# Double-buffering the K/V product buffer in the linear-attention pipeline, with a new layout of the shared SBUF ring

A Trainium2 kernel in raw Bass, reviewed for correctness before it was run.

## The reference

~~~python
import numpy as np
import jax
import jax.numpy as jnp
def _softmax(x, axis=-1):
    return jax.nn.softmax(x, axis=axis)
def _gelu(x):
    return jax.nn.gelu(x, approximate=True)
def _silu(x):
    return jax.nn.silu(x)
def _sigmoid(x):
    return jax.nn.sigmoid(x)
def _layernorm(x, axis=-1, eps=1e-05):
    m = jnp.mean(x, axis=axis, keepdims=True)
    v = jnp.var(x, axis=axis, keepdims=True)
    return (x - m) / jnp.sqrt(v + eps)
def _scatter_add(tgt, idx, src, axis=0):
    return tgt.at[idx].add(src)
def _segment_sum(src, seg, n):
    return jax.ops.segment_sum(src, seg, n)
kernel_name = 'mk_seq_postln_d2_jaxref_r4_618889'
def setup_inputs(seed: int=0):
    np.random.seed(seed)
    _w = jnp.asarray
    def _L0_attn_setup():
        import jax, jax.numpy as jnp
        import numpy as np
        DIM = 256
        HEADS = 16
        DIM_HEAD = 64
        WS = 128
        LOOK_B = 1
        LOOK_F = 1
        SCALE = 8.0
        PAD_VALUE = -1
        NEG = -jnp.finfo(jnp.float32).max
        def l2norm(x):
            n = jnp.linalg.norm(x, axis=-1, keepdims=True)
            return x / jnp.maximum(n, 1e-12)
        def rotate_half(x):
            x1, x2 = jnp.split(x, 2, axis=-1)
            return jnp.concatenate([-x2, x1], axis=-1)
        def look_around(x, pad_value):
            pad_width = [(0, 0)] * x.ndim
            pad_width[1] = (LOOK_B, LOOK_F)
            xp = jnp.pad(x, pad_width, constant_values=pad_value)
            w = x.shape[1]
            return jnp.concatenate([xp[:, i:i + w] for i in range(LOOK_B + LOOK_F + 1)], axis=2)
        key = jax.random.key(seed)
        k1, k2, k3 = jax.random.split(key, 3)
        b, n = (2, 2048)
        return {'x': jax.random.normal(k1, (b, n, DIM), dtype=jnp.float32), 'w_qkv': jax.random.normal(k2, (DIM, 3 * HEADS * DIM_HEAD), dtype=jnp.float32) * DIM ** (-0.5), 'w_out': jax.random.normal(k3, (HEADS * DIM_HEAD, DIM), dtype=jnp.float32) * (HEADS * DIM_HEAD) ** (-0.5), 'q_scale': jnp.ones((DIM_HEAD,), dtype=jnp.float32), 'k_scale': jnp.ones((DIM_HEAD,), dtype=jnp.float32)}
    _L0_attn_in = _L0_attn_setup()
    def _L0_ffn_setup():
        import jax, jax.numpy as jnp
        import numpy as np
        EPS = 1e-05
        key = jax.random.key(seed)
        kx, kw, kb = jax.random.split(key, 3)
        B, S, K, N = (8, 2048, 256, 256)
        x = jax.random.normal(kx, (B, S, K), dtype=jnp.float32)
        W = jax.random.normal(kw, (N, K), dtype=jnp.float32) * 0.02
        weight_scale = jnp.maximum(jnp.max(jnp.abs(W), axis=1, keepdims=True) / 127.0, EPS)
        weight_int8 = jnp.clip(jnp.round(W / weight_scale), -128, 127).astype(jnp.int8)
        bias = jax.random.normal(kb, (N,), dtype=jnp.float32) * 0.01
        return {'x': x, 'weight_int8': weight_int8, 'weight_scale': weight_scale, 'bias': bias}
    _L0_ffn_in = _L0_ffn_setup()
    def _L1_attn_setup():
        import jax, jax.numpy as jnp
        import numpy as np
        B, S, IN_DIM = (8, 1024, 256)
        H, D = (16, 64)
        OUT_DIM = 256
        EPS = 1e-06
        HI = jax.lax.Precision.HIGHEST
        def _feature_map(t):
            return jax.nn.elu(t) + 1.0
        key = jax.random.key(seed)
        ks = jax.random.split(key, 9)
        sx = 1.0 / np.sqrt(IN_DIM)
        so = 1.0 / np.sqrt(H * D)
        return {'x': jax.random.normal(ks[0], (B, S, IN_DIM), jnp.float32), 'wq': jax.random.normal(ks[1], (IN_DIM, H, D), jnp.float32) * sx, 'bq': jnp.zeros((H, D), jnp.float32), 'wk': jax.random.normal(ks[2], (IN_DIM, H, D), jnp.float32) * sx, 'bk': jnp.zeros((H, D), jnp.float32), 'wv': jax.random.normal(ks[3], (IN_DIM, H, D), jnp.float32) * sx, 'bv': jnp.zeros((H, D), jnp.float32), 'wo': jax.random.normal(ks[4], (H, D, OUT_DIM), jnp.float32) * so, 'bo': jnp.zeros((OUT_DIM,), jnp.float32)}
    _L1_attn_in = _L1_attn_setup()
    def _L1_ffn_setup():
        import jax, jax.numpy as jnp
        import numpy as np
        def _bitlinear(x, w_latent):
            scale = jax.lax.stop_gradient(jnp.clip(jnp.mean(jnp.abs(w_latent), axis=1, keepdims=True), 1e-05, None))
            tern = jnp.clip(jnp.round(w_latent / scale), -1.0, 1.0)
            w = w_latent + jax.lax.stop_gradient(tern - w_latent)
            return x @ (w * scale).T
        key = jax.random.key(seed)
        ks = jax.random.split(key, 6)
        dim, hidden, rank = (256, 1024, 16)
        B, S = (4, 1024)
        x = jax.random.normal(ks[0], (B, S, dim), dtype=jnp.float32)
        w_fc = 0.02 * jax.random.normal(ks[1], (hidden, dim), dtype=jnp.float32)
        w_proj = 0.02 * jax.random.normal(ks[2], (dim, hidden), dtype=jnp.float32)
        u = 0.02 * jax.random.normal(ks[3], (hidden, rank), dtype=jnp.float32)
        v = 0.02 * jax.random.normal(ks[4], (rank, dim), dtype=jnp.float32)
        fast_b = jax.random.normal(ks[5], (rank, rank), dtype=jnp.float32)
        gate = jnp.float32(0.05)
        return {'x': x, 'fast_b': fast_b, 'w_fc': w_fc, 'w_proj': w_proj, 'u': u, 'v': v, 'gate': gate}
    _L1_ffn_in = _L1_ffn_setup()
    _d = {'L0_attn_x': _L0_attn_in['x'], 'L0_attn_w_qkv': _L0_attn_in['w_qkv'], 'L0_attn_w_out': _L0_attn_in['w_out'], 'L0_attn_q_scale': _L0_attn_in['q_scale'], 'L0_attn_k_scale': _L0_attn_in['k_scale'], 'L0_ffn_weight_int8': _L0_ffn_in['weight_int8'], 'L0_ffn_weight_scale': _L0_ffn_in['weight_scale'], 'L0_ffn_bias': _L0_ffn_in['bias'], 'L1_attn_wq': _L1_attn_in['wq'], 'L1_attn_bq': _L1_attn_in['bq'], 'L1_attn_wk': _L1_attn_in['wk'], 'L1_attn_bk': _L1_attn_in['bk'], 'L1_attn_wv': _L1_attn_in['wv'], 'L1_attn_bv': _L1_attn_in['bv'], 'L1_attn_wo': _L1_attn_in['wo'], 'L1_attn_bo': _L1_attn_in['bo'], 'L1_ffn_fast_b': _L1_ffn_in['fast_b'], 'L1_ffn_w_fc': _L1_ffn_in['w_fc'], 'L1_ffn_w_proj': _L1_ffn_in['w_proj'], 'L1_ffn_u': _L1_ffn_in['u'], 'L1_ffn_v': _L1_ffn_in['v'], 'L1_ffn_gate': _L1_ffn_in['gate']}
    _x0 = _d['L0_attn_x']
    _d['L0_attn_x'] = jax.random.normal(jax.random.fold_in(jax.random.key(seed), 1), (16, 512, 256), dtype=_x0.dtype)
    del _x0
    return _d
def reference(L0_attn_x, L0_attn_w_qkv, L0_attn_w_out, L0_attn_q_scale, L0_attn_k_scale, L0_ffn_weight_int8, L0_ffn_weight_scale, L0_ffn_bias, L1_attn_wq, L1_attn_bq, L1_attn_wk, L1_attn_bk, L1_attn_wv, L1_attn_bv, L1_attn_wo, L1_attn_bo, L1_ffn_fast_b, L1_ffn_w_fc, L1_ffn_w_proj, L1_ffn_u, L1_ffn_v, L1_ffn_gate):
    def _L0_attn_ref(x, w_qkv, w_out, q_scale, k_scale):
        import jax, jax.numpy as jnp
        import numpy as np
        DIM = 256
        HEADS = 16
        DIM_HEAD = 64
        WS = 128
        LOOK_B = 1
        LOOK_F = 1
        SCALE = 8.0
        PAD_VALUE = -1
        NEG = -jnp.finfo(jnp.float32).max
        def l2norm(x):
            n = jnp.linalg.norm(x, axis=-1, keepdims=True)
            return x / jnp.maximum(n, 1e-12)
        def rotate_half(x):
            x1, x2 = jnp.split(x, 2, axis=-1)
            return jnp.concatenate([-x2, x1], axis=-1)
        def look_around(x, pad_value):
            pad_width = [(0, 0)] * x.ndim
            pad_width[1] = (LOOK_B, LOOK_F)
            xp = jnp.pad(x, pad_width, constant_values=pad_value)
            w = x.shape[1]
            return jnp.concatenate([xp[:, i:i + w] for i in range(LOOK_B + LOOK_F + 1)], axis=2)
        b, n, _ = x.shape
        inner = HEADS * DIM_HEAD
        qkv = x @ w_qkv
        q, k, v = jnp.split(qkv, 3, axis=-1)
        def to_heads(t):
            return t.reshape(b, n, HEADS, DIM_HEAD).transpose(0, 2, 1, 3)
        q, k, v = map(to_heads, (q, k, v))
        q = l2norm(q) * q_scale
        k = l2norm(k) * k_scale
        B = b * HEADS
        q, k, v = (t.reshape(B, n, DIM_HEAD) for t in (q, k, v))
        w = n // WS
        bq = q.reshape(B, w, WS, DIM_HEAD) * SCALE
        bk = look_around(k.reshape(B, w, WS, DIM_HEAD), float(PAD_VALUE))
        bv = look_around(v.reshape(B, w, WS, DIM_HEAD), float(PAD_VALUE))
        seq3 = WS * (LOOK_B + 1 + LOOK_F)
        inv_freq = 1.0 / 10000.0 ** (jnp.arange(0, DIM_HEAD, 2, dtype=jnp.float32) / DIM_HEAD)
        t_pos = jnp.arange(seq3, dtype=jnp.float32)
        freqs = t_pos[:, None] * inv_freq[None, :]
        freqs = jnp.concatenate([freqs, freqs], axis=-1)
        qf = freqs[-WS:]
        bq = bq * jnp.cos(qf) + rotate_half(bq) * jnp.sin(qf)
        bk = bk * jnp.cos(freqs) + rotate_half(bk) * jnp.sin(freqs)
        seq = jnp.arange(n, dtype=jnp.int32)
        b_t = seq.reshape(1, w, WS)
        bk_t = look_around(b_t, PAD_VALUE)
        bq_t = b_t[..., :, None]
        bq_k = bk_t[..., None, :]
        pad_mask = bq_k == PAD_VALUE
        window_mask = (bq_k - WS * LOOK_F > bq_t) | (bq_t > bq_k + WS * LOOK_B) | pad_mask
        sim = jnp.einsum('bwid,bwjd->bwij', bq, bk)
        sim = jnp.where(window_mask, NEG, sim)
        attn = jax.nn.softmax(sim, axis=-1)
        out = jnp.einsum('bwij,bwjd->bwid', attn, bv)
        out = out.reshape(b, HEADS, n, DIM_HEAD).transpose(0, 2, 1, 3).reshape(b, n, inner)
        return out @ w_out
    def _L0_ffn_ref(x, weight_int8, weight_scale, bias):
        import jax, jax.numpy as jnp
        import numpy as np
        EPS = 1e-05
        B, S, K = x.shape
        x2 = x.reshape(-1, K)
        x_scale = jnp.maximum(jnp.abs(x2).max() / 127.0, EPS)
        x_int8 = jnp.clip(jnp.round(x2 / x_scale), -128, 127).astype(jnp.int8)
        acc_i32 = jax.lax.dot_general(x_int8, weight_int8.T, dimension_numbers=(((1,), (0,)), ((), ())), preferred_element_type=jnp.int32)
        out = acc_i32.astype(jnp.float32) * x_scale * weight_scale.T
        out = out + bias
        return out.reshape(B, S, -1)
    def _L1_attn_ref(x, wq, bq, wk, bk, wv, bv, wo, bo):
        import jax, jax.numpy as jnp
        import numpy as np
        B, S, IN_DIM = (8, 1024, 256)
        H, D = (16, 64)
        OUT_DIM = 256
        EPS = 1e-06
        HI = jax.lax.Precision.HIGHEST
        def _feature_map(t):
            return jax.nn.elu(t) + 1.0
        q = jnp.einsum('bsi,ihd->bshd', x, wq) + bq
        k = jnp.einsum('bsi,ihd->bshd', x, wk) + bk
        v = jnp.einsum('bsi,ihd->bshd', x, wv) + bv
        Q = _feature_map(q)
        K = _feature_map(k)
        KV = jnp.einsum('bshd,bshd->bhd', K, v, precision=HI)
        Ksum = jnp.sum(K, axis=1)
        Z = 1.0 / (Q * Ksum[:, None, :, :] + EPS)
        attn = Q * KV[:, None, :, :] * Z
        out = jnp.einsum('bshd,hdo->bso', attn, wo) + bo
        return jax.nn.gelu(out)
    def _L1_ffn_ref(x, fast_b, w_fc, w_proj, u, v, gate):
        import jax, jax.numpy as jnp
        import numpy as np
        def _bitlinear(x, w_latent):
            scale = jax.lax.stop_gradient(jnp.clip(jnp.mean(jnp.abs(w_latent), axis=1, keepdims=True), 1e-05, None))
            tern = jnp.clip(jnp.round(w_latent / scale), -1.0, 1.0)
            w = w_latent + jax.lax.stop_gradient(tern - w_latent)
            return x @ (w * scale).T
        h = _bitlinear(x, w_fc) + gate * (x @ v.T @ fast_b.T @ u.T)
        r = jnp.maximum(h, 0.0)
        return _bitlinear(r * r, w_proj)
    x = L0_attn_x
    x = _layernorm(x + _L0_attn_ref(x, L0_attn_w_qkv, L0_attn_w_out, L0_attn_q_scale, L0_attn_k_scale), axis=-1)
    x = _layernorm(x + _L0_ffn_ref(x, L0_ffn_weight_int8, L0_ffn_weight_scale, L0_ffn_bias), axis=-1)
    x = _layernorm(x + _L1_attn_ref(x, L1_attn_wq, L1_attn_bq, L1_attn_wk, L1_attn_bk, L1_attn_wv, L1_attn_bv, L1_attn_wo, L1_attn_bo), axis=-1)
    x = _layernorm(x + _L1_ffn_ref(x, L1_ffn_fast_b, L1_ffn_w_fc, L1_ffn_w_proj, L1_ffn_u, L1_ffn_v, L1_ffn_gate), axis=-1)
    return x
_drawn_inputs = setup_inputs
def setup_inputs(seed=0):
    import zlib
    import numpy as np
    out = dict(_drawn_inputs(seed))
    spreads = {'L0_attn_q_scale': (1.0, 0.589),
     'L0_attn_k_scale': (1.0, 0.584),
     'L1_attn_bq': (0.0, 2.0),
     'L1_attn_bk': (0.0, 2.0),
     'L1_attn_bv': (0.0, 0.1),
     'L1_attn_bo': (0.0, 0.1)}
    factors = {'L0_ffn_bias': 5.145,
     'L1_attn_wq': 35.928,
     'L1_ffn_fast_b': 8.0,
     'L1_ffn_u': 8.0,
     'L1_ffn_v': 8.0}
    for name, (base, spread) in spreads.items():
        noise = np.random.default_rng([zlib.crc32(name.encode()), seed]).standard_normal(out[name].shape)
        drawn = base * np.exp(spread * noise) if base else spread * noise
        out[name] = jnp.asarray(drawn.astype(out[name].dtype))
    for name, factor in factors.items():
        out[name] = (out[name] * factor).astype(out[name].dtype)
    return out
~~~

## The kernel before

This version failed with a data race:

~~~text
RaceCondition: Single-core race (core 0)
WRITE(b_ring) without proper synchronization with prior op WRITE(b_ring) which is DVE instruction #4880, but this WRITE is only synchronized with DVE instructions through #4879.
Prior Instruction I-16248 : DVE TensorScalarPtr wait:S[lay_v_pe]>=1 out=[dt.float32@b_ring_set+6144:[[8192, 128], [1, 512]], dt.float32@b_kv_set:[[8, 128], [1, 1]]] in=[dt.float32@b_ring_set+6144:[[8192, 128], [1, 512]], 1, dt.float32@v_up_set:[[512, 128], [1, 512]]] op0=AluOpType.mult reverse0=False op1=AluOpType.mult reverse1=False apply_transpose=False is_tensor_scalar_addr=False is_scalar_tensor_tensor=True is_tensor_tensor_scan=False negate_second_output=False  update:S[lay_v_dve]++1
Current Instruction I-16250 : DVE TensorScalarPtr wait:S[lay_ke_act]>=2 out=[dt.float32@b_ring_set+6144:[[8192, 128], [1, 512]], dt.float32@b_su_set+1:[[16, 128], [1, 1]]] in=[dt.float32@k_set:[[512, 128], [1, 512]], dt.float32@b_one_bk_set+1:[[8, 128], [1, 1]], dt.float32@b_ring_set+5120:[[8192, 128], [1, 512]]] op0=AluOpType.add reverse0=False op1=AluOpType.max reverse1=False apply_transpose=False is_tensor_scalar_addr=False is_scalar_tensor_tensor=True is_tensor_tensor_scan=False negate_second_output=False  update:S[lay_ku_dve]++1
~~~

Parts that the change does not touch are left out, as marked.

~~~python
import itertools
import math
from contextlib import ExitStack
import numpy as np
import concourse.bass as bass
from concourse import mybir
from concourse.alu_op_type import AluOpType as ALU
F32 = mybir.dt.float32
F32R = mybir.dt.float32r
BF16 = mybir.dt.bfloat16
INT8, INT32 = (mybir.dt.int8, mybir.dt.int32)
ACT = mybir.ActivationFunctionType
AX = mybir.AxisListType
P = 128
B, S, DIM = (16, 512, 256)
TT = S // P
DC = DIM // P
HEADS, DH = (16, 64)
PAIRS = HEADS // 2
PW = 2 * DH
WS = 128
NW = S // WS
HD = HEADS * DH
HC = HD // P
HID = 1024
FC = HID // P
RANK = 16
Q_GAIN = 8.0
LN_EPS = 1e-05
NORM_FLOOR = 1e-12
SCALE_FLOOR = 1e-05
LIN_EPS = 1e-06
MASKED = 1e+30
INT_MAX, INT_MIN = (127.0, -128.0)
ROUND = 1.5 * 2.0 ** 23
GELU_C, GELU_A = (math.sqrt(2.0 / math.pi), 0.044715)
def semaphores(nc, prefix, *names):
    return {name: nc.alloc_semaphore(f"{prefix}_{name}") for name in names}
# ... lines 39 to 44 left out
class Norm:
# ... lines 46 to 54 left out
    def stats(self, e, unit, rows, tiles=range(TT)):
# ... lines 56 to 58 left out
        if tiles[-1] == TT - 1:
# ... lines 60 to 66 left out
            if due(unit):
                e.wait_ge(g['shift_pool'], unit)
            e.tensor_scalar(self.minus[:, :], self.mv[:, :, 0], -1.0, None, ALU.mult)
            e.tensor_scalar(self.ve[:, :], self.mv[:, :, 1], LN_EPS, None, ALU.add).then_inc(g['var_dve'], 1)
    def rstd(self, e, unit):
        g = self.sems
# ... lines 73 to 76 left out
        e.wait_ge(g['rstd_pool'], unit + 1)
        e.tensor_tensor(self.shift[:, :], self.minus[:, :], self.rs[:, :], ALU.mult).then_inc(g['shift_pool'], 1)
    def apply(self, e, unit, rows):
        g = self.sems
# ... lines 81 to 87 left out
def setup_attention(nc, io, mem):
    s = semaphores(nc, 'set1', 'load', 'late', 'hi_act', 'zero')
    arrived = [nc.alloc_semaphore(f'set1_wqkv{c}') for c in range(DC)]
# ... lines 91 to 96 left out
    with nc.Block() as block:
# ... lines 98 to 126 left out
        def _(e):
            e.wait_ge(s['load'], 16 * len(loads))
            trig = mem['trig']
            for g, (gain, scale) in enumerate(((-Q_GAIN, mem['q_scale']), (1.0, mem['k_scale']))):
                for t in range(TT):
                    for h in range(2):
                        col = (2 * g + h) * DH
                        e.scalar_tensor_tensor(mem['cos'][:, t, col:col + DH], trig[:, t, 2 * g, :], gain,
                            scale[:, :], ALU.mult, ALU.mult)
                        swapped = scale[:, :].rearrange('p (s d) -> p s d', s=2)[:, ::-1, :]
                        e.scalar_tensor_tensor(mem['sin'][:, t, col:col + DH].rearrange('p (s d) -> p s d', s=2),
                            trig[:, t, 2 * g + 1, :].rearrange('p (s d) -> p s d', s=2), gain, swapped, ALU.mult,
                            ALU.mult)
            e.wait_ge(s['hi_act'], 2)
            low_part(e, 1)
def run_attention(nc, io, mem, psum):
    SC, TP, PJ, QK = (psum['sc'], psum['tp'], psum['pj'], psum['qk'])
    TPS = (TP, SC[0][0])
# ... lines 145 to 153 left out
    def span(w):
        lo, hi = (max(0, w - 1), min(NW - 1, w + 1))
        return lo, hi, (hi - lo + 1) * WS
    def rows(h):
# ... lines 158 to 387 left out
    def dve_rotate(e, m, t):
# ... lines 389 to 391 left out
        qk = PJ[t % 2][:, 0:2 * PW]
        e.tensor_tensor(ra[:, t % 2, :], qk, mem['cos'][:, t, :], ALU.mult)
        half = 'p (h s d) -> p h s d'
        last = e.tensor_tensor(rb[:, t % 2, :].rearrange(half, h=4, s=2),
            qk.rearrange(half, h=4, s=2)[:, :, ::-1, :], mem['sin'][:, t, :].rearrange(half, h=4, s=2), ALU.mult)
        last.then_inc(g['rot_dve'], 1)
    def dve_norms(e, m):
        e.wait_ge(g['sq_act'], TT * m + TT)
        e.tensor_reduce(ss[:, 0, :], sq[:, :, :].rearrange('p t (h d) -> p (t h) d', d=DH), AX.X,
            ALU.add).then_inc(g['raw_dve'], 1)
        e.wait_ge(g['raw_dve'], m + 1)
        e.tensor_scalar(ss[:, 1, :], ss[:, 0, :], NORM_FLOOR ** 2, None, ALU.max).then_inc(g['ss_dve'], 1)
    def dve_q_evacuate(e, m, par):
        e.wait_ge(g['qt_pe'], m + 1)
        e.tensor_copy(qT[par][:, :], QK[:, :]).then_inc(g['qt_dve'], 1)
    def dve_mask_max(e, i, par, w, h):
# ... lines 408 to 413 left out
        e.tensor_tensor_reduce(out=sm[h][w % 2][:, 0:width], in0=SC[w % 2][h][:, 0:width],
            in1=mem['mask'][:, off:off + width], scale=rn[:, par,
                4 * w + h:4 * w + h + 1], scalar=3e+38, op0=ALU.add,
            op1=ALU.min, accum_out=nm[:, w, h:h + 1]).then_inc(g['sm_dve'], 1)
    def dve_reciprocals(e, i, w):
# ... lines 419 to 424 left out
    def dve_residual(e, seq, k):
        e.wait_ge(g['op_pe'], 2 * seq + k + 1)
        if k == 0:
            e.wait_ge(g['x_keep'], 16 * (seq + 1))
            if due(seq):
                e.wait_ge(g['y_out'], 16 * seq)
        e.tensor_tensor(halves(mem['res'], k), QK[:, :], halves(mem['xres'], k), ALU.add).then_inc(g['op_dve'], 1)
    def dve_stats(e, seq, k):
        e.wait_ge(g['op_dve'], 2 * seq + k + 1)
        norm.stats(e, seq, mem['res'], (2 * k, 2 * k + 1))
    def dve_amax(e, seq, t):
# ... lines 436 to 439 left out
        slot = mem['amax'][:, col:col + 1] if isinstance(seq, int) else mem['amax'][:, bass.ds(col, 1)]
        e.tensor_reduce(slot, mem['res'][:, t, :], AX.X, ALU.max, apply_absolute_value=True)
    def dve_half(e, at):
        n, p, u, i, w = (at.pair, at.p, at.u, at.window, at.w)
# ... lines 444 to 483 left out
    def pool_rotate(e, m, par, t):
        e.wait_ge(g['rot_dve'], TT * m + t + 1)
        e.tensor_tensor(qr[par][:, t, :], ra[:, t % 2, :], rb[:, t % 2, :], ALU.add).then_inc(g['rot_pool'], 1)
    def pool_k_norm(e, m, par):
        e.wait_ge(g['rn_act'], m + 1)
# ... lines 489 to 491 left out
        e.tensor_tensor(keys, keys, factor.unsqueeze(3).to_broadcast([P, TT, 2, DH]),
            ALU.mult).then_inc(g['kn_pool'], 1)
    def pool_softmax(e, i, w):
        lo, hi, width = span(w)
        e.wait_ge(g['rc_dve'], i + 1)
        e.sem_inc(g['gate'], 1)
        for h in range(2):
            row = ex[h][w][:, 0:width]
            e.tensor_scalar(row, row, 0.0, rc[:, w, h:h + 1], ALU.add, ALU.mult).then_inc(g['exn_pool'], 1)
    def pool_half(e, at):
        n, p, u, i, w = (at.pair, at.p, at.u, at.window, at.w)
# ... lines 503 to 607 left out
def attention_memory(nc, stack, amax):
    def sb(name, shape, dt=F32):
        return stack.enter_context(nc.sbuf_tensor('a_' + name, shape, dt))
# ... lines 611 to 626 left out
def attention_psum(nc, stack):
    def ps(name):
        return stack.enter_context(nc.psum_tensor(name, [P, 512], F32))
# ... lines 630 to 632 left out
def setup_layers(nc, io, mem, psum):
# ... lines 634 to 637 left out
    WQ = 3 * DC
    arrived = [nc.alloc_semaphore(f'set2_wqkv{k}') for k in range(WQ)]
    stages = [flat(t) for t in mem['y2'] + mem['y3'][0:2]]
    groups = [(io['w_fc'], FC, DIM), (io['w_proj'], DIM // P, HID)]
    EVACS = 4
# ... lines 643 to 655 left out
    with nc.Block() as block:
# ... lines 657 to 693 left out
        def _(e):
# ... lines 695 to 700 left out
            e.partition_all_reduce(mem['top'][:, 1:2], mem['top'][:, 0:1], P,
                bass.bass_isa.ReduceOp.max).then_inc(s['amax_pool'], 1)
            for k in range(WQ):
                which, c = divmod(k, DC)
# ... lines 705 to 708 left out
        def _(e):
# ... lines 710 to 714 left out
            top = mem['top']
            e.tensor_reduce(top[:, 0:1], mem['amax'][:, :], AX.X, ALU.max).then_inc(s['top_dve'], 1)
            for group, (_, count, n) in enumerate(groups):
                e.wait_ge(s['rows'], 16 * (group + 1))
                w, dn, up = (tiles(mem[k], n) for k in ('w_rows', 'w_less', 'w_tern'))
                st = mem['wst']
                link(e.tensor_reduce(st[:, 0, 0:count], w, AX.X, ALU.add, apply_absolute_value=True))
                link(e.tensor_scalar(st[:, 1, 0:count], st[:, 0, 0:count], 1.0 / n, SCALE_FLOOR, ALU.mult, ALU.max))
                e.tensor_scalar(st[:, 2, 0:count], st[:, 1, 0:count], 0.5, None, ALU.mult)
                link(e.tensor_scalar(st[:, 3, 0:count], st[:, 1, 0:count], -0.5, None, ALU.mult))
                for c in range(count):
                    last = e.tensor_scalar(dn[:, c, :], w[:, c, :], st[:, 3, c:c + 1], None, ALU.is_lt)
# ... lines 727 to 730 left out
                if group:
                    last.then_inc(s['rounded_dve'], 1)
                    for c in range(count):
                        last = e.tensor_scalar(mem['diag'][:, c * P:(c + 1) * P], ident[:, :], st[:, 1, c:c + 1],
                            None, ALU.mult)
                    last.then_inc(s['diag_dve'], 1)
                    continue
                link(last)
                link(e.tensor_tensor(dn, up, w, ALU.subtract))
                link(e.tensor_tensor(dn, dn, w, ALU.add))
                for c in range(count):
                    last = e.tensor_scalar(up[:, c, :], dn[:, c, :], st[:, 1, c:c + 1], None, ALU.mult)
                last.then_inc(s['rounded_dve'], 1)
                e.wait_ge(s['amax_pool'], 1)
                link(e.tensor_scalar(mem['xs'][:, 0:1], top[:, 1:2], 1.0 / INT_MAX, SCALE_FLOOR, ALU.mult,
                    ALU.max))
                link(e.reciprocal(mem['xs'][:, 1:2], mem['xs'][:, 0:1]))
                e.wait_ge(s['load'], 16 * n_loads)
                e.tensor_copy(flat(mem['w8']), flat(mem['w8raw']).bitcast(INT8))
                e.tensor_copy(mem['ident16'][:, :], ident[:, :])
                for name in ('q', 'k'):
                    e.tensor_scalar(mem['nb' + name][:, :], mem['b' + name][:, :], -1.0, None, ALU.mult)
                    e.tensor_scalar(mem['one_b' + name][:, :], mem['b' + name][:, :], 1.0, None, ALU.add)
                for k in range(HID // 512):
                    e.wait_ge(s['lr_pe'], k + 1)
# ... lines 756 to 758 left out
                for i in range(DC * HID // 512):
                    c, k = divmod(i, 2)
                    e.wait_ge(s['lr_pe'], i + 3)
                    part = mem['fc_t'][:, c, k * 512:(k + 1) * 512]
                    e.scalar_tensor_tensor(part, low_rank[i][:, :], mem['gate'][:, 0:1], part, ALU.mult,
                        ALU.add).then_inc(s['lr_dve'], 1)
            for i in range(DC * HID // 512):
                c, k = divmod(i, 2)
# ... lines 767 to 796 left out
def run_layers(nc, io, mem, psum):
    K_BANK, V_BANK, Q_BANK = psum['a']
    O, D, T = (psum['o'], psum['d'], psum['t'])
# ... lines 800 to 807 left out
    FIRST, LAST = (-3, B + 2)
# ... lines 809 to 879 left out
    def pe_k(e, s, c):
        if c == 0:
            e.wait_ge(g['y2l_dve'], 2 * s + 2)
        if due(HC * s + c):
            e.wait_ge(g['ku_dve'], HC * s + c)
        pe_chunk(e, 1, K_BANK, s, c).then_inc(g['k_pe'], 1)
    def pe_v(e, s, c):
        if inside(s - 3):
            e.wait_ge(g['sq_dve'], FC * (s - 3) + c + 1)
        elif due(HC * s + c):
            e.wait_ge(g['v_dve'], HC * s + c)
        pe_chunk(e, 2, V_BANK, s, c).then_inc(g['v_pe'], 1)
    def pe_q(e, s, c):
        if due(HC * s + c):
# ... lines 894 to 908 left out
    def pe_up(e, s, c):
# ... lines 910 to 913 left out
        elif due(FC * s + c):
            e.wait_ge(g['sq_dve'], FC * s + c)
        pe_split_product(e, V_BANK, mem['fhi'], mem['flo'], mem['y3hi'], mem['y3lo'], c).then_inc(g['h_pe'], 1)
    def pe_down(e, s, c):
        e.wait_ge(g['rl_pool'], FC * s + c + 1)
# ... lines 919 to 938 left out
            pe_y3(e, b - 1, 0)
        if inside(down[0]):
            pe_down(e, *down)
        if c == 1 and inside(b + 2):
            pe_round_transpose(e, b + 2)
        if c in (2, 3) and inside(b + 2):
            pe_int8(e, b + 2, c - 2)
        if c == 7 and inside(b - 1):
            pe_y3(e, b - 1, 1)
    def act_high(e, pe, out, dst, s, c):
        e.wait_ge(g[pe], 2 * s + c + 1)
        e.activation(dst[:, c, :], T[:, :], ACT.Copy).then_inc(g[out], 1)
    def act_round(e, s):
        e.wait_ge(g['qf_dve'], 2 * s + 2)
        if due(s):
            e.wait_ge(g['xi_pe'], s)
        e.activation(flat(mem['xi']), flat(mem['qf']), ACT.Identity,
            bias=mem['unround'][:, 0:1]).then_inc(g['xr_act'], 1)
    def act_round_transposed(e, s):
        e.wait_ge(g['xi_pe'], s + 1)
        if due(s):
            e.wait_ge(g['f0_pe'], 2 * s)
        e.activation(flat(mem['xi_t']), T16, ACT.Copy).then_inc(g['xi_act'], 1)
    def act_negative_exp(e, bank, buf, c, bias, part, out, event):
        e.activation(buf, bank[:, :], ACT.Relu, bias=mem[bias][:, c:c + 1], scale=-1.0).then_inc(g[part], 1)
        e.wait_ge(g[part], event + 1)
        e.activation(buf, buf, ACT.Exp, scale=-1.0).then_inc(g[out], 1)
    def act_k(e, s, c):
        e.wait_ge(g['k_pe'], HC * s + c + 1)
        act_negative_exp(e, K_BANK, mem['ek'], c, 'nbk', 'kr_act', 'ke_act', HC * s + c)
    def act_q(e, s, c):
        e.wait_ge(g['q_pe'], HC * s + c + 1)
        act_negative_exp(e, Q_BANK, mem['eq'], c, 'nbq', 'qr_act', 'qe_act', HC * s + c)
    def act_q_inverse(e, s, c):
        n = HC * s + c
        e.wait_ge(g['qu_dve'], n + 1)
        if due(n - 1):
            e.wait_ge(g['at_dve'], n - 1)
        z = mem['z'][c % 2]
        e.activation(z, mem['uq'][c % 2], ACT.Ln, bias=mem['eps'][:, 0:1],
            scale=mem['su'][:, s % 2, c:c + 1]).then_inc(g['ql_act'], 1)
        e.wait_ge(g['ql_act'], n + 1)
        e.activation(z, z, ACT.Exp, bias=mem['ln_eps'][:, 0:1], scale=-1.0).then_inc(g['qz_act'], 1)
    def act_relu(e, s, c):
        n = FC * s + c
        e.wait_ge(g['h_pe'], n + 1)
        if due(n - 1):
            e.wait_ge(g['sq_dve'], n - 1)
        e.activation(mem['r'][c % 2], V_BANK[:, :], ACT.Relu).then_inc(g['r_act'], 1)
    def act_square_high(e, s, c):
        n = FC * s + c
        e.wait_ge(g['sq_dve'], n + 1)
        if due(n - 1):
            e.wait_ge(g['d_pe'], n - 1)
        e.activation(mem['rhi'][c % 2][:, :], mem['sq'][c % 2], ACT.Copy).then_inc(g['rh_act'], 1)
    def act_gelu(e, s, k):
        e.wait_ge(g['o_dve'], 2 * s + k + 1)
        e.activation(mem['g1'][:, k, :], mem['gx'][:, k, :], ACT.Square).then_inc(g['gs_act'], 1)
    def act_gelu_gate(e, s, k):
        e.wait_ge(g['gc_dve'], 2 * (2 * s + k) + 2)
        t = mem['g2'][:, k, :]
        e.activation(t, t, ACT.Exp, scale=-2.0 * GELU_C).then_inc(g['gl_act'], 1)
        e.wait_ge(g['gl_act'], 2 * (2 * s + k) + 1)
        e.activation(t, t, ACT.Ln, bias=1.0).then_inc(g['gl_act'], 1)
        e.wait_ge(g['gl_act'], 2 * (2 * s + k) + 2)
        e.activation(t, t, ACT.Exp, scale=-1.0).then_inc(g['gz_act'], 1)
    def act_step(e, b, c):
        kv, at, square = (kv_unit(b, c), at_unit(b, c), square_unit(b, c))
        if inside(square[0]):
            act_square_high(e, *square)
        if c == 0 and inside(b - 2):
            act_high(e, 'y3_pe', 'y3h_act', mem['y3hi'], b - 2, 1)
        if c == 1 and inside(b + 2):
            act_round(e, b + 2)
        if c == 7 and inside(b - 1):
            n3.apply(e, b - 1, y3_rows(b - 1))
        if inside(kv[0]):
            act_k(e, *kv)
        if inside(at[0]):
            act_q_inverse(e, *at)
        if c == 0 and inside(b + 1):
            act_high(e, 'y2_pe', 'y2h_act', mem['y2hi'][(b + 1) % 2], b + 1, 0)
        if inside(b):
            act_q(e, b, c)
        if c == 0 and inside(b + 1):
            act_high(e, 'y2_pe', 'y2h_act', mem['y2hi'][(b + 1) % 2], b + 1, 1)
        if c == 2 and inside(b - 1):
            for k in range(2):
                act_gelu(e, b - 1, k)
        if c in (3, 4) and inside(b - 1):
            act_gelu_gate(e, b - 1, c - 3)
        if c == 5 and inside(b - 3):
            n4.apply(e, b - 3, y3_rows(b - 3))
        if c == 6 and inside(b + 2):
            n2.apply(e, b + 2, y2_rows(b + 2))
        if inside(b - 2):
            act_relu(e, b - 2, c)
        if c == 1 and inside(b + 2):
            act_round_transposed(e, b + 2)
        if c == 7 and inside(b - 1):
            act_high(e, 'y3_pe', 'y3h_act', mem['y3hi'], b - 1, 0)
    def dve_round(e, s):
        e.wait_ge(g['y_in'], 16 * (s + 1))
        if due(s):
            e.wait_ge(g['xr_act'], s)
        q, y = (flat(mem['qf']), flat(mem['y1']))
        e.tensor_scalar(q, y, xs[:, 1:2], INT_MIN, ALU.mult, ALU.max).then_inc(g['qf_dve'], 1)
        e.wait_ge(g['qf_dve'], 2 * s + 1)
        e.tensor_scalar(q, q, INT_MAX, ROUND, ALU.min, ALU.add).then_inc(g['qf_dve'], 1)
    def dve_int8_scale(e, s, k):
        e.wait_ge(g['f0_pe'], 2 * s + k + 1)
        if k == 0 and due(s - 3):
            e.wait_ge(g['y3_pool'], 2 * (s - 3))
        e.scalar_tensor_tensor(tile_pair(y2_rows(s), k), bank_rows(T), xs[:, 0:1], row_pair('ws'), ALU.mult,
            ALU.mult).then_inc(g['f0_dve'], 1)
    def dve_low(e, act, out, dst, hi, s, c):
        e.wait_ge(g[act], 2 * s + c + 1)
        e.tensor_tensor(dst[:, c, :], T[:, :], hi[:, c, :].bitcast(F32), ALU.subtract).then_inc(g[out], 1)
    def dve_k(e, s, c):
        e.wait_ge(g['ke_act'], HC * s + c + 1)
        e.scalar_tensor_tensor(mem['uk'], K_BANK[:, :], mem['one_bk'][:, c:c + 1], mem['ek'], ALU.add, ALU.max,
            accum_out=mem['su'][:, s % 2, c:c + 1]).then_inc(g['ku_dve'], 1)
    def dve_v(e, s, c):
        e.wait_ge(g['ku_dve'], HC * s + c + 1)
        e.wait_ge(g['v_pe'], HC * s + c + 1)
        e.scalar_tensor_tensor(mem['uk'], mem['uk'], 1.0, V_BANK[:, :], ALU.mult, ALU.mult,
            accum_out=mem['kv'][:, c:c + 1]).then_inc(g['v_dve'], 1)
    def dve_sums(e, s):
        e.wait_ge(g['v_dve'], HC * s + HC)
        ks, kb, inv, cc = (mem['su'][:, s % 2, :], *(mem[k][:, :] for k in ('kb', 'ki', 'cc')))
        e.reciprocal(inv, ks)
        e.tensor_tensor(kb, ks, mem['bv'][:, :], ALU.mult).then_inc(g['kv_dve'], 1)
        e.wait_ge(g['kv_dve'], 4 * s + 1)
        e.tensor_tensor(kb, kb, mem['kv'][:, :], ALU.add).then_inc(g['kv_dve'], 1)
        e.wait_ge(g['kv_dve'], 4 * s + 2)
        e.tensor_tensor(cc, kb, inv, ALU.mult).then_inc(g['kv_dve'], 1)
        e.wait_ge(g['kv_dve'], 4 * s + 3)
        e.tensor_scalar(mem['nc'][:, :], cc, -1.0, None, ALU.mult).then_inc(g['kv_dve'], 1)
    def dve_at(e, s, c):
        n = HC * s + c
        e.wait_ge(g['qz_act'], n + 1)
        if c == 0:
            e.wait_ge(g['kv_dve'], 4 * s + 4)
        if due(n - 1):
            e.wait_ge(g['o_pe'], n - 1)
        e.tensor_scalar(mem['at'][c % 2], mem['z'][c % 2], mem['nc'][:, c:c + 1], mem['cc'][:, c:c + 1], ALU.mult,
            ALU.add).then_inc(g['at_dve'], 1)
    def dve_q(e, s, c):
        n = HC * s + c
        e.wait_ge(g['qe_act'], n + 1)
        e.tensor_scalar(mem['eq'], mem['eq'], -1.0, 1.0, ALU.add, ALU.add).then_inc(g['qt_dve'], 1)
        e.wait_ge(g['qt_dve'], n + 1)
        if due(n - 1):
            e.wait_ge(g['ql_act'], n - 1)
        e.scalar_tensor_tensor(mem['uq'][c % 2], Q_BANK[:, :], mem['one_bq'][:, c:c + 1], mem['eq'], ALU.add,
            ALU.max).then_inc(g['qu_dve'], 1)
    def dve_square(e, s, c):
        n = FC * s + c
        e.wait_ge(g['r_act'], n + 1)
        if due(n - 1):
            e.wait_ge(g['rl_pool'], n - 1)
        e.scalar_tensor_tensor(mem['sq'][c % 2], V_BANK[:, :], 0.0, mem['r'][c % 2], ALU.max,
            ALU.mult).then_inc(g['sq_dve'], 1)
    def dve_out_bias(e, s, k):
        e.wait_ge(g['o_pe'], HC * s + HC)
        if k == 0 and due(s):
            e.wait_ge(g['gm_dve'], 2 * s)
        e.tensor_tensor(bank_rows(mem['gx'][:, k, :]), bank_rows(O[k]), row_pair('bo'),
            ALU.add).then_inc(g['o_dve'], 1)
    def dve_gelu_inner(e, s, k):
        e.wait_ge(g['gb_pool'], 2 * s + k + 1)
        t = mem['g2'][:, k, :]
        e.tensor_tensor(t, mem['g1'][:, k, :], mem['gx'][:, k, :], ALU.mult).then_inc(g['gc_dve'], 1)
        e.wait_ge(g['gc_dve'], 2 * (2 * s + k) + 1)
        e.tensor_scalar(t, t, -25.0, None, ALU.max).then_inc(g['gc_dve'], 1)
    def dve_gelu(e, s, k):
        e.wait_ge(g['gz_act'], 2 * s + k + 1)
        e.tensor_tensor(mem['g1'][:, k, :], mem['g2'][:, k, :], mem['gx'][:, k, :], ALU.mult).then_inc(g['gm_dve'],
            1)
    def dve_down(e, s, k):
        e.wait_ge(g['d_pe'], FC * s + FC)
        if k == 0 and due(s):
            e.wait_ge(g['y4_pool'], 2 * s)
        e.tensor_tensor(bank_rows(mem['dn'][:, k, :]), bank_rows(D[k]), row_pair('psc'),
            ALU.mult).then_inc(g['p_dve'], 1)
    def dve_stats(e, norm, added, s, rows):
        e.wait_ge(g[added], 2 * s + 2)
        norm.stats(e, s, rows)
    def dve_step(e, b, c):
        kv, at = (kv_unit(b, c), at_unit(b, c))
        if c == 0 and inside(b - 2):
            dve_low(e, 'y3h_act', 'y3l_dve', mem['y3lo'], mem['y3hi'], b - 2, 1)
        if c == 1 and inside(b - 3):
            for k in range(2):
                dve_down(e, b - 3, k)
        if c == 2 and inside(b - 1):
            for k in range(2):
                dve_out_bias(e, b - 1, k)
        if c in (3, 4) and inside(b + 2):
            dve_int8_scale(e, b + 2, c - 3)
        if c == 4 and inside(b - 3):
            dve_stats(e, n4, 'y4_pool', b - 3, y3_rows(b - 3))
        if c == 5 and inside(b - 1):
            dve_gelu(e, b - 1, 1)
        if c == 6 and inside(b - 1):
            dve_stats(e, n3, 'y3_pool', b - 1, y3_rows(b - 1))
        if c == 7 and inside(b + 3):
            dve_round(e, b + 3)
        if inside(kv[0]):
            dve_k(e, *kv)
            dve_v(e, *kv)
        if c == 0 and inside(b):
            dve_sums(e, b)
        if inside(at[0]):
            dve_at(e, *at)
        if c == 0 and inside(b + 1):
            dve_low(e, 'y2h_act', 'y2l_dve', mem['y2lo'][(b + 1) % 2], mem['y2hi'][(b + 1) % 2], b + 1, 0)
        if inside(b):
            dve_q(e, b, c)
        if c == 0 and inside(b + 1):
            dve_low(e, 'y2h_act', 'y2l_dve', mem['y2lo'][(b + 1) % 2], mem['y2hi'][(b + 1) % 2], b + 1, 1)
        if c == 3 and inside(b - 1):
            for k in range(2):
                dve_gelu_inner(e, b - 1, k)
        if c == 4 and inside(b - 1):
            dve_gelu(e, b - 1, 0)
        if c == 5 and inside(b + 2):
            dve_stats(e, n2, 's2_pool', b + 2, y2_rows(b + 2))
        if inside(b - 2):
            dve_square(e, b - 2, c)
        if c == 7 and inside(b - 1):
            dve_low(e, 'y3h_act', 'y3l_dve', mem['y3lo'], mem['y3hi'], b - 1, 0)
    def pool_bias(e, s):
        e.wait_ge(g['y_in'], 16 * (s + 1))
        e.wait_ge(g['qf_dve'], 2 * s + 1)
        e.tensor_tensor(mem['y1'][:, :, :], mem['y1'][:, :, :],
            mem['bias'][:, :].unsqueeze(1).to_broadcast([P, TT, DIM]), ALU.add).then_inc(g['yb_pool'], 1)
    def pool_int8_sum(e, s, k):
        e.wait_ge(g['f0_dve'], 2 * s + k + 1)
        e.wait_ge(g['yb_pool'], s + 1)
        rows = halves(y2_rows(s), k)
        e.tensor_tensor(rows, rows, halves(mem['y1'], k), ALU.add).then_inc(g['s2_pool'], 1)
    def pool_gelu_inner(e, s, k):
        e.wait_ge(g['gs_act'], 2 * s + k + 1)
        e.tensor_scalar(mem['g1'][:, k, :], mem['g1'][:, k, :], GELU_A, 1.0, ALU.mult,
            ALU.add).then_inc(g['gb_pool'], 1)
    def pool_gelu_sum(e, s, k):
        e.wait_ge(g['gm_dve'], 2 * s + k + 1)
        if k == 0 and due(s - 2):
            e.wait_ge(g['y_out'], 16 * (s - 2))
        e.tensor_tensor(halves(y3_rows(s), k), mem['g1'][:, k, :], halves(y2_rows(s), k),
            ALU.add).then_inc(g['y3_pool'], 1)
    def pool_down_sum(e, s, k):
        e.wait_ge(g['p_dve'], 2 * s + k + 1)
        rows = halves(y3_rows(s), k)
        e.tensor_tensor(rows, rows, mem['dn'][:, k, :], ALU.add).then_inc(g['y4_pool'], 1)
    def pool_square_low(e, s, c):
        n = FC * s + c
        e.wait_ge(g['rh_act'], n + 1)
        if due(n - 1):
            e.wait_ge(g['d_pe'], n - 1)
        e.tensor_tensor(mem['rlo'][c % 2][:, :], mem['sq'][c % 2], mem['rhi'][c % 2][:, :].bitcast(F32),
            ALU.subtract).then_inc(g['rl_pool'], 1)
    def pool_step(e, b, c):
        square = square_unit(b, c)
        if inside(square[0]):
            pool_square_low(e, *square)
        if c == 0 and inside(b + 2):
            pool_bias(e, b + 2)
        if c == 1 and inside(b - 3):
            for k in range(2):
                pool_down_sum(e, b - 3, k)
        if c == 2 and inside(b - 1):
            for k in range(2):
                pool_gelu_inner(e, b - 1, k)
        if c in (3, 4) and inside(b + 2):
            pool_int8_sum(e, b + 2, c - 3)
        if c == 4 and inside(b - 3):
            n4.rstd(e, b - 3)
        if c == 5 and inside(b - 1):
            for k in range(2):
                pool_gelu_sum(e, b - 1, k)
        if c == 5 and inside(b + 2):
            n2.rstd(e, b + 2)
        if c == 6 and inside(b - 1):
            n3.rstd(e, b - 1)
    def all_steps(e, step):
        for b in range(FIRST, LAST + 1):
            for c in range(HC):
                step(e, b, c)
    y1 = io['y1'].rearrange('(b t p) d -> b p t d', t=TT, p=P)
    out = io['out'].rearrange('(b t p) d -> b p t d', t=TT, p=P)
    with nc.Block() as block:
        @block.sync
        def _(e):
            for b in range(FIRST, LAST + 1):
                if inside(b + 3):
                    if due(b + 3):
                        e.wait_ge(g['s2_pool'], 2 * (b + 3))
                    e.dma_start(mem['y1'][:, :, :], y1[b + 4]).then_inc(g['y_in'], 16)
                if inside(b - 3):
                    e.wait_ge(n4.sems['y_act'], b - 2)
                    e.dma_start(out[b - 3], y3_rows(b - 3)[:, :, :]).then_inc(g['y_out'], 16)
            e.wait_ge(g['y_in'], 16 * B)
            e.wait_ge(g['y_out'], 16 * B)
        @block.gpsimd
        def _(e):
            all_steps(e, pool_step)
        @block.scalar
        def _(e):
            all_steps(e, act_step)
        @block.vector
        def _(e):
            all_steps(e, dve_step)
        @block.tensor
        def _(e):
            all_steps(e, pe_step)
def layers_memory(nc, stack, amax):
    def sb(name, shape, dt=F32):
        return stack.enter_context(nc.sbuf_tensor('b_' + name, shape, dt))
    mem = {k: sb(k, v) for k, v in dict(wo=[P, HC, DIM], ident=[P, P], ring=[P, 16, S], y1=[P, TT, DIM], qf=[P, TT,
        DIM], ws=[P, DIM], bo=[P, DIM], bias=[P, DIM], psc=[P, DIM], g1=[P, 2, S], g2=[P, 2, S], dn=[P, 2, S],
        half=[P, TT], eps=[P, 1], ln_eps=[P, 1], unround=[P, 1], xs=[P, 2], top=[P, 2], gate=[P, 1], wst=[P, 4, FC],
        nbq=[P, HC], nbk=[P, HC], bq=[P, HC], bk=[P, HC], one_bq=[P, HC], one_bk=[P, HC], bv=[P, HC],
        su=[P, 2, HC], kv=[P, HC], kb=[P, HC], ki=[P, HC], cc=[P, HC], nc=[P, HC], **Norm.buffers('ln2'),
        **Norm.buffers('ln3'), **Norm.buffers('ln4')).items()}
    mem['whi'], mem['wlo'] = (sb(k, [P, 3, DC, HD], F32R) for k in ('whi', 'wlo'))
    mem['fhi'], mem['flo'] = (sb(k, [P, DC, HID], F32R) for k in ('fhi', 'flo'))
    mem['proj_t'] = sb('proj_t', [P, FC, DIM], F32R)
    for k, n in dict(y2=4, y3=3).items():
        mem[k] = [sb(f'{k}_{i}', [P, TT, DIM]) for i in range(n)]
    for k in ('y2hi', 'y2lo'):
        mem[k] = [sb(f'{k}{i}', [P, DC, S], F32R) for i in range(2)]
    mem['y3hi'], mem['y3lo'] = (sb(k, [P, DC, S], F32R) for k in ('y3hi', 'y3lo'))
    for k in ('rhi', 'rlo'):
        mem[k] = [sb(f'{k}{i}', [P, S], F32R) for i in range(2)]
    mem['w8raw'] = sb('w8raw', [P, DC, DIM // 4], INT32)
    mem['w8'], mem['ident16'] = (sb('w8', [P, DC, DIM], BF16), sb('ident16', [P, P], BF16))
    mem['xi'], mem['xi_t'] = (sb('xi', [P, TT, DIM], BF16), sb('xi_t', [P, DC, S], BF16))
    ring = mem['ring']
    for i, k in enumerate(('at', 'z', 'r', 'sq', 'uq')):
        mem[k] = [ring[:, 2 * i + j, :] for j in range(2)]
    mem['ek'], mem['eq'], mem['uk'] = (ring[:, i, :] for i in (10, 11, 12))
    mem['gx'] = ring[:, 13:15, :]
    rows = flat(ring)
    for i, k in enumerate(('w_rows', 'w_less', 'w_tern')):
        mem[k] = rows[:, 4 * S * i:4 * S * (i + 1)]
    mem['fc_t'] = rows[:, 12 * S:16 * S].rearrange('p (c n) -> p c n', c=DC)
    mem['bu'], mem['u_t'] = (flat(mem['g1'])[0:RANK, :], flat(mem['g2'])[0:RANK, :])
    mem['v'], mem['fb'] = (mem['qf'][0:RANK, 0, :], mem['qf'][0:RANK, 1, 0:RANK])
    mem['ones'], mem['diag'] = (mem['dn'][:, 0, 0:P], mem['dn'][:, 1, 0:DIM])
    mem['amax'] = amax
    return mem
def layers_psum(nc, stack):
    def ps(name):
        return stack.enter_context(nc.psum_tensor(name, [P, 512], F32))
    return {'a': [ps(k) for k in ('k', 'v_up', 'q')], 'o': [ps('out0'), ps('out1')],
        'd': [ps('down0'), ps('down1')], 't': ps('t')}
def build(nc, io):
    with ExitStack() as both:
        amax = both.enter_context(nc.sbuf_tensor('amax', [P, TT * B], F32))
        with ExitStack() as stack:
            mem, psum = (attention_memory(nc, stack, amax), attention_psum(nc, stack))
            setup_attention(nc, io, mem)
            run_attention(nc, io, mem, psum)
        with ExitStack() as stack:
            mem, psum = (layers_memory(nc, stack, amax), layers_psum(nc, stack))
            setup_layers(nc, io, mem, psum)
            run_layers(nc, io, mem, psum)
def pair_columns(w):
    w = w.reshape(DC, P, 3, PAIRS, PW).transpose(1, 0, 3, 2, 4)
    return np.ascontiguousarray(w.reshape(P, DC, 3 * HD))
def rotary_tables():
    inv_freq = (1.0 / 10000.0 ** (np.arange(0, DH, 2, dtype=np.float32) / DH)).astype(np.float32)
    n = np.arange(S)[:, None]
    sign = np.where(np.arange(DH) < DH // 2, -1.0, 1.0)
    out = []
    for shift in (WS, 0):
        angle = np.concatenate([(n + shift) * inv_freq.astype(np.float64)] * 2, axis=1)
        out += [np.cos(angle), np.sin(angle) * sign]
    return np.stack(out, axis=1).astype(np.float32)
def chunk_columns(w):
    w = np.stack(w).reshape(3, DC, P, HD)
    return np.ascontiguousarray(w.transpose(2, 0, 1, 3).reshape(P, 3 * DC, HD))
def chunk_bias(v):
    return np.ascontiguousarray(v.reshape(HC, P).T)
def kernel(**inputs):
    import concourse.bacc as bacc
    from concourse.bass_utils import run_bass_kernel_spmd
    a = {k: np.asarray(v) for k, v in inputs.items()}
    arrays = {'x': a['L0_attn_x'].reshape(B * S, DIM), 'wqkv0': pair_columns(a['L0_attn_w_qkv']),
        'wo0': a['L0_attn_w_out'], 'q_scale': a['L0_attn_q_scale'], 'k_scale': a['L0_attn_k_scale'],
        'trig': rotary_tables(), 'ident': np.eye(P, dtype=np.float32),
        'w8': np.ascontiguousarray(a['L0_ffn_weight_int8'].T).view(np.int32),
        'ws': a['L0_ffn_weight_scale'].reshape(DIM), 'bias': a['L0_ffn_bias'],
        'wqkv1': chunk_columns([a['L1_attn_wq'], a['L1_attn_wk'], a['L1_attn_wv']]),
        'bq': chunk_bias(a['L1_attn_bq']), 'bk': chunk_bias(a['L1_attn_bk']), 'bv': chunk_bias(a['L1_attn_bv']),
        'wo1': a['L1_attn_wo'].reshape(HD, DIM), 'bo': a['L1_attn_bo'], 'fast_b': a['L1_ffn_fast_b'],
        'w_fc': a['L1_ffn_w_fc'], 'w_proj': a['L1_ffn_w_proj'], 'u_t': np.ascontiguousarray(a['L1_ffn_u'].T),
        'v': a['L1_ffn_v'], 'gate': a['L1_ffn_gate'].reshape(1, 1)}
    nc = bacc.Bacc('TRN2', target_bir_lowering=False, num_devices=1)
    io = {k: nc.dram_tensor(k, v.shape, mybir.dt.from_np(v.dtype), kind='ExternalInput').ap() for k,
        v in arrays.items()}
    io['y1'] = nc.dram_tensor('y1', ((B + 1) * S, DIM), F32, kind='Internal').ap()
    io['out'] = nc.dram_tensor('out', (B * S, DIM), F32, kind='ExternalOutput').ap()
    build(nc, io)
    result = run_bass_kernel_spmd(nc, [arrays], core_ids=[0])
    return result.results[0]['out'].reshape(B, S, DIM)
~~~

## The change

The second phase pipelines four stages over 16 sequences, in eight column chunks per sequence. This revision gives the K feature-map result `uk` two slots chosen by `c % 2`, so that the Vector engine can start one chunk's `dve_k` while the previous chunk's in-place `dve_v` is still finishing. The ring is laid out afresh to make room: `uk` takes slots 10 and 11, `ek` 12, `eq` 13 and `gx` 14 to 15. No semaphore is added, because the waits already present order a slot's reuse two chunks later.

~~~diff
--- before.py
+++ after.py
@@ -1055,14 +1055,15 @@
         e.wait_ge(g[act], 2 * s + c + 1)
         e.tensor_tensor(dst[:, c, :], T[:, :], hi[:, c, :].bitcast(F32), ALU.subtract).then_inc(g[out], 1)
     def dve_k(e, s, c):
         e.wait_ge(g['ke_act'], HC * s + c + 1)
-        e.scalar_tensor_tensor(mem['uk'], K_BANK[:, :], mem['one_bk'][:, c:c + 1], mem['ek'], ALU.add, ALU.max,
+        e.scalar_tensor_tensor(mem['uk'][c % 2], K_BANK[:, :], mem['one_bk'][:, c:c + 1], mem['ek'], ALU.add,
+            ALU.max,
             accum_out=mem['su'][:, s % 2, c:c + 1]).then_inc(g['ku_dve'], 1)
     def dve_v(e, s, c):
         e.wait_ge(g['ku_dve'], HC * s + c + 1)
         e.wait_ge(g['v_pe'], HC * s + c + 1)
-        e.scalar_tensor_tensor(mem['uk'], mem['uk'], 1.0, V_BANK[:, :], ALU.mult, ALU.mult,
+        e.scalar_tensor_tensor(mem['uk'][c % 2], mem['uk'][c % 2], 1.0, V_BANK[:, :], ALU.mult, ALU.mult,
             accum_out=mem['kv'][:, c:c + 1]).then_inc(g['v_dve'], 1)
     def dve_sums(e, s):
         e.wait_ge(g['v_dve'], HC * s + HC)
         ks, kb, inv, cc = (mem['su'][:, s % 2, :], *(mem[k][:, :] for k in ('kb', 'ki', 'cc')))
@@ -1277,10 +1278,11 @@
     mem['xi'], mem['xi_t'] = (sb('xi', [P, TT, DIM], BF16), sb('xi_t', [P, DC, S], BF16))
     ring = mem['ring']
     for i, k in enumerate(('at', 'z', 'r', 'sq', 'uq')):
         mem[k] = [ring[:, 2 * i + j, :] for j in range(2)]
-    mem['ek'], mem['eq'], mem['uk'] = (ring[:, i, :] for i in (10, 11, 12))
-    mem['gx'] = ring[:, 13:15, :]
+    mem['uk'] = [ring[:, i, :] for i in (10, 11)]
+    mem['ek'], mem['eq'] = (ring[:, i, :] for i in (12, 13))
+    mem['gx'] = ring[:, 14:16, :]
     rows = flat(ring)
     for i, k in enumerate(('w_rows', 'w_less', 'w_tern')):
         mem[k] = rows[:, 4 * S * i:4 * S * (i + 1)]
     mem['fc_t'] = rows[:, 12 * S:16 * S].rearrange('p (c n) -> p c n', c=DC)
~~~

## The check

The check is the build for the chip, then a run in the instruction-level simulator with its race detector on. The run must end, and the outputs must be finite and agree with the reference within bounds. The ways it can end:

A. it passes
B. a data race: two accesses to the same memory (SBUF, PSUM or DRAM) that nothing orders, a PSUM bank conflict among them
C. a semaphore race: a wait that different increments can meet, or an increment or clear that is not ordered with a wait and can change what the wait sees
D. deadlock or hang: instructions wait on each other for ever, whether the build finds the cycle, the simulator stops, or the run times out
E. NaN or inf turns up in an output or on the way
F. wrong values: finite, but they differ from the reference by more than the check allows
G. a read of memory that was never written or still holds another tile's data, or an access out of bounds
H. the build refuses the kernel: no space, an operand or instruction that the hardware rules do not allow, or a check of the builder such as low-precision accumulation
I. the chip stops the program with an error

## The review, before the run

**The reported race.** With n = 8s+c, `dve_k(n)` now overwrites what `dve_v(n-2)` wrote. In between, `dve_v(n-1)` waits `ku_dve >= n`, which is `dve_k(n-1)`, an instruction later than `dve_v(n-2)` on the same engine. The earlier report shows that the detector counts synchronisation "through #N" per engine, so this reuse is ordered. HC is 8, so the parity alternates across sequence boundaries too.

**Ring layout.** Slots 0–9 hold `at, z, r, sq, uq`, then 10–11 `uk`, 12 `ek`, 13 `eq`, 14–15 `gx`. That is 16 of 16 with no overlap. `fc_t` aliases slots 12–15 only in the setup block, as the old layout already did for 12–14.

**`ek` and `eq`, single slots.** `act_k(n+1)` needs `k_pe`, and `pe_k` waits `ku_dve` for chunk n. The q path needs the matching `qu_dve` wait, which lies in unseen lines under `if due(HC * s + c)`. Safe if that wait is as expected.

**`z`, `uq`, `at`, `sq`.** Each has two slots with an n-1 wait (`at_dve`, `ql_act`, `o_pe`, `rl_pool`). Counts agree.

**`gx`, `g1`, `g2`, `dn`.** `dve_out_bias` waits `gm_dve >= 2s`. The `gc_dve` and `gl_act` counts (two per half) match. `y3_pool` reaches the Vector engine through `dve_stats` before `g1` is reused.

**`su`.** Parity by `s % 2` separates sequence s from s+1. The reader two sequences back is covered by the `qz_act` wait in `dve_at`.

**`cc` and `nc`, single copies.** These are the least trustworthy buffers. `dve_sums(b)` writes all eight columns at step (b, 0), and `dve_at(s, c)` reads one column of each. The place of `dve_at` can be derived although `at_unit` is unseen.

In `act_step`, `act_q_inverse(*at)` stands before `act_q(b, c)`. It waits `qu_dve >= n+1`, which needs `dve_q(n)`, which needs `qe_act >= n+1` from `act_q(n)`. So the `at` unit must lag by at least one step, or the engines would deadlock. The `ql_act >= n+1` wait also forces units to run in order. Chunk (b-1, 7) therefore cannot run before step (b, 0).

In `dve_step` at c = 0 the order is `dve_sums(e, b)`, then `dve_at(e, *at)`. With the natural lag of one, step (1, 0) runs `dve_sums(1)` and then `dve_at(0, 7)`.

The last operation of `dve_sums` is `e.tensor_scalar(mem['nc'][:, :], cc, -1.0, None, ALU.mult).then_inc(g['kv_dve'], 1)`. For s = 1 it raises `kv_dve` to 8. The next Vector instruction reads `mem['nc'][:, 7:8]`. Its waits are `qz_act >= 8` and `o_pe >= 6`; both were earned by older work, and neither can depend on the `nc` write. The only `kv_dve` wait in `dve_at`, `kv_dve >= 4 * s + 4`, stands under `if c == 0`.

Program order on one Vector queue does not make a read after write safe; the Trainium skill's VectorE page measures a `[P,1]` scalar operand read stale in exactly this pattern. The detector already rejected a same-engine pair one instruction apart. This is a read of `b_nc` synchronised only through the instruction before its writer.

The order is wrong in meaning too. Chunk 7 of sequences 0–14 would use the next sequence's `cc` and `nc`. A wait alone would turn the race into wrong values; the repair is to run `dve_at` before `dve_sums`, or to keep two copies by `s % 2`.

The earlier run stopped at `dve_k(0, 1)`, before step (1, 0), so it says nothing about this place.

**Numerics otherwise.** `at = cc - cc*z`, with z = eps/(Q·Ksum+eps), matches the reference. No dtype or shape changes.

Chances: A 3%, B 86%, C 1%, D 2%, E 1%, F 5%, G 1%, H 1%, I 0%.

Forecast: B.

## The result

The version failed with a data race.

~~~text
RaceCondition: Single-core race (core 0)
READ(b_nc) without proper synchronization with prior op WRITE(b_nc) which is DVE instruction #4973, but this READ is only synchronized with DVE instructions through #4972.
Prior Instruction I-16451 : DVE TensorScalarPtr wait:S[lay_kv_dve]>=7 out=[dt.float32@b_nc_set:[[8, 128], [1, 8]]] in=[dt.float32@b_cc_set:[[8, 128], [1, 8]], -1] op0=AluOpType.mult reverse0=False op1=AluOpType.bypass reverse1=False apply_transpose=False is_tensor_scalar_addr=False is_scalar_tensor_tensor=False is_tensor_tensor_scan=False negate_second_output=False  update:S[lay_kv_dve]++1
Current Instruction I-16454 : DVE TensorScalarPtr wait:S[lay_o_pe]>=6 out=[dt.float32@b_ring_set+512:[[8192, 128], [1, 512]]] in=[dt.float32@b_ring_set+1536:[[8192, 128], [1, 512]], dt.float32@b_nc_set+7:[[8, 128], [1, 1]], dt.float32@b_cc_set+7:[[8, 128], [1, 1]]] op0=AluOpType.mult reverse0=False op1=AluOpType.add reverse1=False apply_transpose=False is_tensor_scalar_addr=False is_scalar_tensor_tensor=False is_tensor_tensor_scan=False negate_second_output=False  update:S[lay_at_dve]++1
~~~

## The repair

A later version passed the same check. Against the failing version:

~~~diff
--- before.py
+++ after.py
@@ -1142,22 +1142,22 @@
         if c == 5 and inside(b - 1):
             dve_gelu(e, b - 1, 1)
         if c == 6 and inside(b - 1):
             dve_stats(e, n3, 'y3_pool', b - 1, y3_rows(b - 1))
         if c == 7 and inside(b + 3):
             dve_round(e, b + 3)
         if inside(kv[0]):
             dve_k(e, *kv)
             dve_v(e, *kv)
+        if inside(at[0]):
+            dve_at(e, *at)
         if c == 0 and inside(b):
             dve_sums(e, b)
-        if inside(at[0]):
-            dve_at(e, *at)
         if c == 0 and inside(b + 1):
             dve_low(e, 'y2h_act', 'y2l_dve', mem['y2lo'][(b + 1) % 2], mem['y2hi'][(b + 1) % 2], b + 1, 0)
         if inside(b):
             dve_q(e, b, c)
         if c == 0 and inside(b + 1):
             dve_low(e, 'y2h_act', 'y2l_dve', mem['y2lo'][(b + 1) % 2], mem['y2hi'][(b + 1) % 2], b + 1, 1)
         if c == 3 and inside(b - 1):
             for k in range(2):
                 dve_gelu_inner(e, b - 1, k)
@@ -1233,18 +1233,20 @@
         @block.sync
         def _(e):
             for b in range(FIRST, LAST + 1):
                 if inside(b + 3):
                     if due(b + 3):
                         e.wait_ge(g['s2_pool'], 2 * (b + 3))
                     e.dma_start(mem['y1'][:, :, :], y1[b + 4]).then_inc(g['y_in'], 16)
                 if inside(b - 3):
                     e.wait_ge(n4.sems['y_act'], b - 2)
+                    if due(b - 3):
+                        e.wait_ge(g['y_out'], 16 * (b - 3))
                     e.dma_start(out[b - 3], y3_rows(b - 3)[:, :, :]).then_inc(g['y_out'], 16)
             e.wait_ge(g['y_in'], 16 * B)
             e.wait_ge(g['y_out'], 16 * B)
         @block.gpsimd
         def _(e):
             all_steps(e, pool_step)
         @block.scalar
         def _(e):
             all_steps(e, act_step)
~~~

## Which parts matter

Each of these was run through the same check:

- only the part of the repair at lines 1151 to 1154 (from `if c == 0 and inside(b):`) of the failing version: failed with a semaphore race ("SemaphoreRace: SP (I-12048) increments semaphore 213:lay_y_out from 16 to 32 and is not ordered after Pool (I-12311)'s wait for it >= 16, which can be met by SP (I-12044) (incremented it to 16) and also by this update: on hardware the wait may pass after either.")
- only the part of the repair at lines 1242 to 1242 (from `e.dma_start(out[b - 3], y3_rows(b - 3)[:, :, :]).then_inc(g['y_out'], `) of the failing version: failed with a data race, as before

## Why

**The lines.** `dve_step` runs these in this order at c = 0:

`dve_sums(e, b)`, then `dve_at(e, *at)`.

`cc` and `nc` exist once, as `[P, HC]`. `dve_sums` rewrites all eight columns, while `dve_at` reads one column per chunk. Its only wait on that data is `e.wait_ge(g['kv_dve'], 4 * s + 4)`, under `if c == 0`.

**Counting out the message.**
- The writer waits for `lay_kv_dve` >= 7. In `dve_sums` the last wait is `4 * s + 3`, so s = 1: it is the `nc` write, which raises `kv_dve` from 7 to 8.
- The reader waits for `lay_o_pe` >= 6. In `dve_at` that is n - 1, so n = 7: sequence 0, chunk 7. The operands agree: `b_nc_set+7` and `b_cc_set+7` are column 7, ring offset 512 is `at[1]`, and offset 1536 is `z[1]`.

So `dve_sums(1)` had just overwritten `nc` when the last chunk of sequence 0 came to read it. That chunk has c = 7, so it skips the `kv_dve` wait, and its `qz_act` and `o_pe` waits cannot depend on the new `nc`. The Vector engine is therefore known finished only as far as the `nc` write's own wait, `kv_dve` >= 7, reaches. That covers the `cc` write and not the `nc` write, which fits "only synchronized with DVE instructions through #4972".

The `cc` read is thus ordered after its write, but the write belongs to sequence 1. A wait for `kv_dve` >= 8 would satisfy the ordering and leave chunk 7 of sequence 0 with sequence 1's factors (not run). The same order recurs for sequences 0 to 14.

**The change under review.** The order in `dve_step` stood in the earlier version too. That run's report names DVE #4880 as the prior write, on `b_ring`; this one got past it and names #4973, on `b_nc`. The two `uk` slots stay in the passing version. They did not cause this fault but exposed it.

**What the repair does.** Moving `dve_at` above `dve_sums` cures the race. Chunk 7 reads its own sequence's `cc` and `nc`, already covered by the `kv_dve` wait its chunk 0 made. The overwrite follows, and the `cc` and `nc` writes wait on `kv_dve` values raised by instructions later in the queue than that read. With the move alone the `b_nc` report is gone and the check stops at another fault. The repaired version's values also agree with the reference, so the repair does not merely silence the checker.

**The other line.** The added `y_out` wait has nothing to do with `nc`: alone it failed "with a data race, as before". It removes a second fault that the first had hidden. Every output store adds 16 to `y_out`, and the sync block could issue store 1 while store 0 was in flight. Pool's wait for >= 16 fits `pool_gelu_sum` at s = 3, where `16 * (s - 2)` is 16. Increments of either store could meet it, as the tool says. The Trainium skill's DMA page describes this: increments of a later DMA can fill an earlier one's count. Waiting for `16 * (b - 3)` before each store keeps one in flight. This is also a cure, since the count then means that store 0 has landed.

**Not settled.** No run shows how large the value error would have been. The bodies of `at_unit` and `due` are left out, but the counts in the message fix the trip without them.

## On a chip

Yes, there would be harm: with this order the last chunk of sequences 0 to 14 is scaled with `cc` already rewritten for the next sequence, which follows from the code. The Trainium skill's VectorE page adds that a `[P,1]` statistic from the preceding Vector op, used as a scalar operand with no semaphore between the two, was measured to be read stale, so `nc` could be the old sequence's value beside the new `cc`; either way the result is wrong.

## The review in hindsight

The forecast and the place were right, to the column and the trip. The deciding step was to derive the lag of the `at` unit from `act_step`, where `act_q_inverse` stands before `act_q`. That put `dve_at(0, 7)` after `dve_sums(1)`. The review then saw that the only `kv_dve` wait in `dve_at` stands under `if c == 0`. It also saw that a wait alone would leave the wrong sequence's values.

There is one real flaw. The review never counted `y_out`, gave C 1%, and offered the reordering as the repair. The run of that part alone failed with a semaphore race. The code showed it: the sync block issues `e.dma_start(out[b - 3], y3_rows(b - 3)[:, :, :]).then_inc(g['y_out'], 16)` with no wait for the previous store, while `pool_gelu_sum` waits for the intermediate value `16 * (s - 2)`. This did not alter the letter, since the data race came first.

## What to carry to other kernels

When a pipeline stage lags its producer by a step, write out the step where the sequence number changes, and check that the lagging reader of a single-copy buffer runs before the next sequence's writer. A wait placed only under the first chunk protects the later chunks only until that buffer is rewritten. Before adding a wait to silence a race report, check whose data the reader should see. Where several DMAs add to one semaphore and someone waits for an intermediate count, check that none beyond that count can be in flight before the counted ones have landed.
